# Attention probabilities transposed through VectorE blocks and a DRAM round trip, with scores three steps ahead, streamed per-phase weights and re-budgeted SBUF tags

A Trainium2 kernel in Tile, reviewed for correctness before it was run.

## The reference

~~~python
import numpy as np
import jax
import jax.numpy as jnp
def _softmax(x, axis=-1):
    return jax.nn.softmax(x, axis=axis)
def _gelu(x):
    return jax.nn.gelu(x, approximate=True)
def _silu(x):
    return jax.nn.silu(x)
def _sigmoid(x):
    return jax.nn.sigmoid(x)
def _layernorm(x, axis=-1, eps=1e-05):
    m = jnp.mean(x, axis=axis, keepdims=True)
    v = jnp.var(x, axis=axis, keepdims=True)
    return (x - m) / jnp.sqrt(v + eps)
def _scatter_add(tgt, idx, src, axis=0):
    return tgt.at[idx].add(src)
def _segment_sum(src, seg, n):
    return jax.ops.segment_sum(src, seg, n)
kernel_name = 'mk_recurrent_d1_jaxref_r8_f6554f'
def setup_inputs(seed: int=0):
    np.random.seed(seed)
    _w = jnp.asarray
    def _L0_attn_setup():
        import jax, jax.numpy as jnp
        import numpy as np
        B, L, D = (2, 256, 256)
        H, G, E = (16, 4, 128)
        KV = H // G
        OUT = D
        key = jax.random.key(seed)
        ks = jax.random.split(key, 12)
        s_in = 1.0 / np.sqrt(D)
        s_o = 1.0 / np.sqrt(H * E)
        return {'x': jax.random.normal(ks[0], (B, L, D), jnp.float32), 'Wq': jax.random.normal(ks[1], (D, H * E), jnp.float32) * s_in, 'bq': jnp.zeros((H * E,), jnp.float32), 'Wk': jax.random.normal(ks[2], (D, KV * E), jnp.float32) * s_in, 'bk': jnp.zeros((KV * E,), jnp.float32), 'Wv': jax.random.normal(ks[3], (D, KV * E), jnp.float32) * s_in, 'bv': jnp.zeros((KV * E,), jnp.float32), 'Wo': jax.random.normal(ks[4], (H * E, OUT), jnp.float32) * s_o, 'bo': jnp.zeros((OUT,), jnp.float32), 'gamma': jnp.ones((OUT,), jnp.float32), 'beta': jnp.zeros((OUT,), jnp.float32)}
    _L0_attn_in = _L0_attn_setup()
    def _L0_ffn_setup():
        import jax, jax.numpy as jnp
        import numpy as np
        HIDDEN = 256
        INTER = 1024
        BATCH, LOCAL_SEQ = (2, 512)
        key = jax.random.key(seed)
        k1, k2, k3 = jax.random.split(key, 3)
        h_shard = jax.random.normal(k1, (BATCH, LOCAL_SEQ, HIDDEN), dtype=jnp.float32)
        w_gate_up = jax.random.normal(k2, (2 * INTER, HIDDEN), dtype=jnp.float32) * 0.02
        w_down = jax.random.normal(k3, (HIDDEN, INTER), dtype=jnp.float32) * 0.02
        return {'h_shard': h_shard, 'w_gate_up': w_gate_up, 'w_down': w_down}
    _L0_ffn_in = _L0_ffn_setup()
    _d = {'L0_attn_x': _L0_attn_in['x'], 'L0_attn_Wq': _L0_attn_in['Wq'], 'L0_attn_bq': _L0_attn_in['bq'], 'L0_attn_Wk': _L0_attn_in['Wk'], 'L0_attn_bk': _L0_attn_in['bk'], 'L0_attn_Wv': _L0_attn_in['Wv'], 'L0_attn_bv': _L0_attn_in['bv'], 'L0_attn_Wo': _L0_attn_in['Wo'], 'L0_attn_bo': _L0_attn_in['bo'], 'L0_attn_gamma': _L0_attn_in['gamma'], 'L0_attn_beta': _L0_attn_in['beta'], 'L0_ffn_w_gate_up': _L0_ffn_in['w_gate_up'], 'L0_ffn_w_down': _L0_ffn_in['w_down']}
    _x0 = _d['L0_attn_x']
    _d['L0_attn_x'] = jax.random.normal(jax.random.fold_in(jax.random.key(seed), 1), (4, 512, 256), dtype=_x0.dtype)
    del _x0
    return _d
def reference(L0_attn_x, L0_attn_Wq, L0_attn_bq, L0_attn_Wk, L0_attn_bk, L0_attn_Wv, L0_attn_bv, L0_attn_Wo, L0_attn_bo, L0_attn_gamma, L0_attn_beta, L0_ffn_w_gate_up, L0_ffn_w_down):
    def _L0_attn_ref(x, Wq, bq, Wk, bk, Wv, bv, Wo, bo, gamma, beta):
        import jax, jax.numpy as jnp
        import numpy as np
        B, L, D = (2, 256, 256)
        H, G, E = (16, 4, 128)
        KV = H // G
        OUT = D
        b, l, _ = x.shape
        Q = (x @ Wq + bq).reshape(b, l, H, E)
        K = (x @ Wk + bk).reshape(b, l, KV, E)
        V = (x @ Wv + bv).reshape(b, l, KV, E)
        K = jnp.broadcast_to(K[:, :, None, :, :], (b, l, G, KV, E)).reshape(b, l, H, E)
        V = jnp.broadcast_to(V[:, :, None, :, :], (b, l, G, KV, E)).reshape(b, l, H, E)
        scores = jnp.einsum('blhe,bmhe->bhlm', Q, K) / np.sqrt(E).astype(np.float32)
        mask = jnp.triu(jnp.ones((l, l), jnp.float32), k=1) * -1000000000.0
        attn = jax.nn.softmax(scores + mask[None, None, :, :], axis=-1)
        ctx = jnp.einsum('bhlm,bmhe->blhe', attn, V).reshape(b, l, H * E)
        y = jax.nn.gelu(ctx @ Wo + bo, approximate=False)
        r = x + y
        mu = jnp.mean(r, axis=-1, keepdims=True)
        var = jnp.var(r, axis=-1, keepdims=True)
        return (r - mu) * jax.lax.rsqrt(var + 1e-05) * gamma + beta
    def _L0_ffn_ref(h_shard, w_gate_up, w_down):
        import jax, jax.numpy as jnp
        import numpy as np
        HIDDEN = 256
        INTER = 1024
        BATCH, LOCAL_SEQ = (2, 512)
        batch, local_seq, hidden = h_shard.shape
        gate_up = jnp.einsum('bsh,oh->bso', h_shard, w_gate_up)
        gate, up = jnp.split(gate_up, 2, axis=-1)
        h = jax.nn.silu(gate) * up
        out = jnp.einsum('bsi,hi->bsh', h, w_down)
        return out
    x = L0_attn_x
    xn = _layernorm(x, axis=-1)
    s = _L0_attn_ref(xn, L0_attn_Wq, L0_attn_bq, L0_attn_Wk, L0_attn_bk, L0_attn_Wv, L0_attn_bv, L0_attn_Wo, L0_attn_bo, L0_attn_gamma, L0_attn_beta)
    g = _silu(_L0_ffn_ref(xn, L0_ffn_w_gate_up, L0_ffn_w_down))
    x = x + s * g
    return x
_drawn_inputs = setup_inputs
def setup_inputs(seed=0):
    import zlib
    import numpy as np
    out = dict(_drawn_inputs(seed))
    spreads = {'L0_attn_bq': (0.0, 0.8),
     'L0_attn_bk': (0.0, 0.8),
     'L0_attn_bv': (0.0, 0.8),
     'L0_attn_bo': (0.0, 0.8),
     'L0_attn_gamma': (1.0, 0.6),
     'L0_attn_beta': (0.0, 0.8)}
    factors = {'L0_attn_Wq': 8.0,
     'L0_attn_Wk': 8.0,
     'L0_attn_Wv': 8.0,
     'L0_attn_Wo': 8.0,
     'L0_ffn_w_gate_up': 2.798}
    for name, (base, spread) in spreads.items():
        noise = np.random.default_rng([zlib.crc32(name.encode()), seed]).standard_normal(out[name].shape)
        drawn = base * np.exp(spread * noise) if base else spread * noise
        out[name] = jnp.asarray(drawn.astype(out[name].dtype))
    for name, factor in factors.items():
        out[name] = (out[name] * factor).astype(out[name].dtype)
    return out
~~~

## The kernel before

This version passed the check below.

~~~python
import math
from contextlib import ExitStack, contextmanager, nullcontext
import concourse.bass as bass
import concourse.tile as tile
from concourse import mybir
from concourse.bass import ds, ts
from concourse.masks import make_identity
from concourse._compat import with_exitstack
F32 = mybir.dt.float32
F32R = mybir.dt.float32r
AF = mybir.ActivationFunctionType
ALU = mybir.AluOpType
PSUM = bass.MemoryType.PSUM
DRAM = bass.MemoryType.DRAM
P = 128
EPS = 1e-5
S = 32
MASK = -1e9
HIGHEST = 3.4028235e38
TUNE = {'a0': 0.119, 'a1': 0.3, 's0': 0.673, 's1': 0.335, 't0': 0.293, 't1': 0.231, 'w0': 0.519, 'w1': 0.5, 'o0': -0.076, 'o1': 0.537, 'gelu_at': (0, 1), 'gelu_pos': 0.0, 'fin_g': 1, 'fin_pos': 0.616, 'gelu_behind': 'ctx', 'qd': (1, 2, 1, 0), 'l0': 0.295, 'l1': 0.095, 'l2': 0.234, 'end': {'tab': -1.229, 'T1': 0.136, 'W1': 0.362, 'T0': 0.1, 'W0': 1.019, 'Ob': 0.072, 'Obs': 0.05, 'O1': 0.6, 'O1s': 0, 'O0': 1.0199999999999998, 'key': 'ctx', 'keyb': 'pT', 'G3': 0.1, 'F3': 0.101, 'Gb': 0.5, 'Fb': 0.65, 'vec': True}}
@with_exitstack
def kernel_body(
    ctx: ExitStack,
    tc: tile.TileContext,
    x: bass.AP,
    wq: bass.AP,
    bqT: bass.AP,
    wk: bass.AP,
    bkT: bass.AP,
    wv: bass.AP,
    bvT: bass.AP,
    wo: bass.AP,
    bo: bass.AP,
    gamma: bass.AP,
    beta: bass.AP,
    wguT: bass.AP,
    wdT: bass.AP,
    out: bass.AP,
):
    nc = tc.nc
    B, L, D = x.shape
    E = bqT.shape[0]
    H = bqT.shape[1]
    KV = bkT.shape[1]
    G = H // KV
    INTER = wdT.shape[0]
    NT = L // P
    ND = D // P
    NI = INTER // P
    assert E == P and L == 512 and KV * E == 512 and G == 4 and ND == 2
    SCALE = 1.0 / math.sqrt(E)
    const = ctx.enter_context(tc.tile_pool(name="const", bufs=1))
    work = ctx.enter_context(tc.tile_pool(name="work", bufs=2))
    psum = ctx.enter_context(tc.tile_pool(name="psum", bufs=2, space=PSUM))
    dram = ctx.enter_context(tc.tile_pool(name="dram", bufs=1, space=DRAM))
    latest = {}
    @contextmanager
    def behind(*keys):
        with ExitStack() as stack:
            for k in keys:
                for ins in latest[k]:
                    stack.enter_context(tc.issue_after(ins.ins))
            yield
    def pair(tag, bufs, name, n=512):
        return work.tile([P, 2, n], F32R, tag=tag, bufs=bufs, name=name)
    def split_psum(dst, src, bias=None):
        hi, lo = dst[:, 0], dst[:, 1]
        if bias is None:
            first = nc.scalar.copy(hi, src)
            second = nc.vector.tensor_tensor(lo, src, hi.bitcast(F32), ALU.subtract)
        else:
            first = nc.scalar.activation(hi, src, AF.Identity, bias=bias)
            second = nc.vector.scalar_tensor_tensor(lo, src, bias, hi.bitcast(F32), ALU.add, ALU.subtract)
        return first, second
    def product(out_ap, lhs, rhs, first, last, **kw):
        nc.tensor.matmul(out_ap, lhs[0], rhs[0], start=first, stop=False, **kw)
        nc.tensor.matmul(out_ap, lhs[0], rhs[1], start=False, stop=False, **kw)
        nc.tensor.matmul(out_ap, lhs[1], rhs[0], start=False, stop=last, **kw)
    mhalf = const.tile([P, NT], F32, name="mhalf")
    nc.gpsimd.memset(mhalf, -0.5)
    warm = const.tile([P, 1], F32, name="warm")
    nc.scalar.activation(warm, mhalf[:, 0:1], AF.Silu)
    def split_sbuf(dst, src, hi_on, lo_on):
        if hi_on is nc.scalar:
            nc.scalar.copy(dst[0], src)
        else:
            hi_on.tensor_scalar(dst[0], src, 1.0, 1.0, ALU.mult, ALU.mult)
        lo_on.tensor_tensor(dst[1], src, dst[0].bitcast(F32), ALU.subtract)
    def load_w(name, views, hi_on=None, lo_on=None):
        st = work.tile([P, 1024], F32, tag="stage", bufs=2, name=f"st_{name}")
        at = 0
        for v in views:
            n = math.prod(v.shape[1:])
            dst = st[:, ds(at, n)]
            if len(v.shape) == 3:
                dst = dst.rearrange("p (a n) -> p a n", a=v.shape[1])
            nc.sync.dma_start(dst, v)
            at += n
        w = work.tile([P, 2, 1024], F32R, tag="w", bufs=10, name=f"w_{name}")
        n = 512
        for k in range(1024 // n):
            split_sbuf(
                (w[:, 0, ts(k, n)], w[:, 1, ts(k, n)]), st[:, ts(k, n)], hi_on or nc.gpsimd, lo_on or nc.gpsimd
            )
        return w
    p_tiles = [const.tile([P, NT, L], F32, name=f"p{k}") for k in range(2)]
    def clear(p, n):
        for t in range(NT - 1):
            nc.gpsimd.memset(p[:, t, ds(n - P + (t + 1) * S, P - (t + 1) * S)], 0.0)
    def load_x(b):
        if b < 2:
            t = work.tile([P, NT, D], F32, tag="xT", bufs=2, name=f"x_{b}")
        else:
            t = p_tiles[0][:, ts(b - 2, 2)].rearrange("p a n -> p (a n)").rearrange("p (t d) -> p t d", d=D)
        if b > 0:
            nc.sync.dma_start(t, x[b].rearrange("(t p) d -> p t d", p=P))
        return t
    gu_v = wguT.rearrange("(c p) (u f) -> c p u f", p=P, u=2)
    wd_v = wdT.rearrange("(f p) n -> p f n", p=P)
    wq_v = wq.rearrange("(c p) (r g e) -> c g p r e", p=P, r=G, g=KV)
    wo_v = wo.rearrange("(r g e) n -> g e r n", r=G, g=KV)
    xs = {0: load_x(0)}
    st_first = work.tile([P, ND, 2, 2, P], F32, tag="stage", bufs=2, name="st_gu0")
    def load_first(f):
        for c in range(ND):
            nc.sync.dma_start(st_first[:, c, :, f], gu_v[c][:, :, ts(f, P)])
    for t in range(0, NT, 2):
        for k in range(2):
            nc.sync.dma_start(xs[0][:, t + k], x[0, ts(t + k, P)])
        load_first(t // 2)
    w_first = work.tile([P, 2, 1024], F32R, tag="w", bufs=10, name="w_gu0")
    def split_first(f, lo_on=None):
        v = w_first.rearrange("p s (c u f n) -> p s c u f n", c=ND, u=2, f=2)
        for c in range(ND):
            split_sbuf((v[:, 0, c, :, f], v[:, 1, c, :, f]), st_first[:, c, :, f], nc.scalar, lo_on or nc.gpsimd)
    ident = const.tile([P, P], F32, name="ident")
    make_identity(nc, ident)
    warm_up = psum.tile([P, P], F32, tag="y0", bufs=1, name="warm_up")
    for _ in range(16):
        nc.tensor.transpose(warm_up, ident, ident)
    mv = const.tile([P, B, NT, 2], F32, name="mv")
    rstd = const.tile([P, B, NT], F32, name="rstd")
    def moments(dst, src, name):
        st = work.tile([P, nc.vector.BN_STATS_DIM], F32, tag="st", bufs=4, name=name)
        nc.vector.bn_stats(st, src)
        nc.vector.bn_aggr(dst, st)
    def inverse_root(dst, var):
        nc.vector.tensor_scalar(dst, var, EPS, 1.0, ALU.add, ALU.mult)
        nc.gpsimd.tensor_tensor(dst, dst, mhalf[:, : dst.shape[1]], ALU.pow)
    def stats(b, t0, t1):
        for t in range(t0, t1):
            moments(mv[:, b, t], xs[b][:, t], f"st_{b}_{t}")
        inverse_root(rstd[:, b, t0:t1], mv[:, b, t0:t1, 1])
    xT_dram = [dram.tile([P, ND, 2, L], F32, tag=f"xT{b}", name=f"xT_dram_{b}") for b in range(B)]
    fin_dram = [dram.tile([P, NT, 3, D], F32, tag=f"fin{b}", name=f"fin_dram_{b}") for b in range(B)]
    def normed(b, t):
        xn = work.tile([P, D], F32, tag="xn", bufs=2, name=f"xn_{b}_{t}")
        nc.vector.tensor_scalar(
            xn, xs[b][:, t], mv[:, b, t, 0:1], rstd[:, b, t : t + 1], ALU.subtract, ALU.mult
        )
        nc.sync.dma_start(fin_dram[b][:, t, 0], xn)
        return xn
    xT = {}
    def transposed(b, t):
        if t == 0:
            xT[b] = [pair("pt", 4, f"xT_{b}_{c}") for c in range(ND)]
        xn = [normed(b, t), normed(b, t + 1)]
        pt = psum.tile([P, ND, 2, P], F32, tag="t", bufs=2, name=f"pxt_{b}_{t}")
        for c in range(ND):
            for k in range(2):
                nc.tensor.transpose(pt[:, c, k], xn[k][:, ts(c, P)], ident)
        for c in range(ND):
            dst = xT[b][c][:, :, ds(t * P, 2 * P)]
            latest["xT"] = split_psum(dst, pt[:, c].rearrange("p k q -> p (k q)"))
        if t + 2 == NT:
            for c in range(ND):
                nc.sync.dma_start(xT_dram[b][:, c], xT[b][c].bitcast(F32))
    def reload(b):
        xT[b] = [pair("xT", 2, f"xT_{b}_{c}_again") for c in range(ND)]
        for c in range(ND):
            nc.sync.dma_start(xT[b][c].bitcast(F32), xT_dram[b][:, c])
    def x_pair(b, c):
        return xT[b][c][:, 0], xT[b][c][:, 1]
    stats(0, 0, 1)
    stats(0, 1, 2)
    stats(0, 2, 3)
    stats(0, 3, 4)
    transposed(0, 0)
    split_first(0)
    transposed(0, 2)
    split_first(1)
    wgu = [w_first]
    mask = const.tile([P, L], F32, name="mask")
    nc.gpsimd.memset(mask, 0.0)
    for r in range(G):
        nc.gpsimd.affine_select(
            out=mask[ts(r, S), ds(L - S, S)],
            in_=mask[ts(r, S), ds(L - S, S)],
            compare_op=ALU.is_ge,
            fill=MASK / SCALE,
            base=0,
            pattern=[[-1, S]],
            channel_multiplier=1,
        )
    for s in range(1, 4):
        with behind("xT"):
            wgu.append(
                load_w(
                    f"gu{s}",
                    [gu_v[c][:, :, ts(s, 256)] for c in range(ND)],
                    nc.scalar,
                    nc.gpsimd if s == 2 else nc.vector,
                )
            )
    for b in range(1, B):
        xs[b] = load_x(b)
    wd = [load_w(f"d{s}", [wd_v[:, ts(s, 4)]]) for s in range(2)]
    bq_sb = const.tile([P, H], F32, name="bq_sb")
    bk_sb = const.tile([P, KV], F32, name="bk_sb")
    bv_sb = const.tile([P, KV], F32, name="bv_sb")
    bo_sb = const.tile([P, D], F32, name="bo_sb")
    gb_sb = work.tile([P, 2, D], F32, tag="q0", bufs=2, name="gb_sb")
    gamma_sb, beta_sb = gb_sb[:, 0], gb_sb[:, 1]
    nc.sync.dma_start(gamma_sb, gamma.partition_broadcast(P))
    nc.sync.dma_start(beta_sb, beta.partition_broadcast(P))
    nc.sync.dma_start(bk_sb, bkT)
    nc.sync.dma_start(bq_sb, bqT)
    nc.sync.dma_start(bv_sb, bvT)
    nc.sync.dma_start(bo_sb, bo.partition_broadcast(P))
    ff_tags = [("s", 2), ("s", 2), ("t", 2), ("t", 2), ("mm", 1), ("c", 1)]
    def h_tiles(b):
        if b % 2 == 0 or b + 1 == B:
            for k in range(2 if b % 2 == 0 else 1):
                t = work.tile([P, G, 2, L], F32R, tag="q", bufs=2, name=f"hq_{b}_{k}")
                yield from (t[:, r] for r in range(G))
        else:
            yield from (pair("k", 4, f"hk_{b}_{k}") for k in range(4))
        if b % 2:
            yield from (pair("v", 5, f"hv_{b}_{k}") for k in range(4))
    n_ff = 0
    places = None
    inner = {}
    def gate_up(b, f):
        nonlocal n_ff, places
        ps = []
        w = wgu[f // 2]
        for u in range(2):
            tags = ff_tags if b + 1 < B else ff_tags[:4]
            tag, bufs = tags[n_ff % len(tags)]
            n_ff += 1
            ps.append(psum.tile([P, L], F32, tag=tag, bufs=bufs, name=f"pg_{b}_{f}_{u}"))
        parts = 2 if (b, f) == (0, 0) else 1
        n = L // parts
        for m in range(parts):
            for u in range(2):
                for c in range(ND):
                    at = c * 512 + u * 256 + (f % 2) * P
                    hi, lo = x_pair(b, c)
                    product(
                        ps[u][:, ts(m, n)],
                        (w[:, 0, ds(at, P)], w[:, 1, ds(at, P)]),
                        (hi[:, ts(m, n)], lo[:, ts(m, n)]),
                        m == 0 and c == 0,
                        c == ND - 1,
                        skip_group_check=parts > 1,
                    )
        h = work.tile([P, L], F32, tag="ctx", bufs=2, name=f"h_{b}_{f}")
        nc.scalar.activation(h, ps[0], AF.Silu)
        nc.vector.tensor_tensor(h, h, ps[1], ALU.mult)
        if f == 0:
            places = h_tiles(b)
        hT = next(places)
        nc.scalar.copy(hT[:, 0], h)
        nc.vector.tensor_tensor(hT[:, 1], h, hT[:, 0].bitcast(F32), ALU.subtract)
        inner[b, f] = hT
    def down(b, t):
        pd = psum.tile([P, D], F32, tag=f"y{t % 2}", bufs=1, name=f"pd_{b}_{t}")
        for f in range(NI):
            hT = inner[b, f][:, :, ts(t, P)]
            w = wd[f // 4][:, :, ts(f % 4, D)]
            product(pd, (hT[:, 0], hT[:, 1]), (w[:, 0], w[:, 1]), f == 0, f == NI - 1)
        g = work.tile([P, 3, D], F32, tag="gate", bufs=2, name=f"gate_{b}_{t}")
        latest.setdefault("gate", []).append(nc.scalar.activation(g[:, 0], pd, AF.Silu))
        eng = nc.gpsimd if b + 1 < B else nc.vector
        eng.tensor_tensor(g[:, 1], g[:, 0], gamma_sb, ALU.mult)
        eng.tensor_tensor(g[:, 2], g[:, 0], beta_sb, ALU.mult)
        eng.tensor_tensor(g[:, 2], g[:, 2], xs[b][:, t], ALU.add)
        nc.sync.dma_start(fin_dram[b][:, t, 1:], g[:, 1:])
    kT, vv, qT, probs, pT, ctxT = {}, {}, {}, {}, {}, {}
    wqs, wos = {}, {}
    q0, k0 = {}, {}
    banks = ["mm", "c"]
    def free_bank():
        banks.append(banks.pop(0))
        return banks[-1]
    def whole(dst, t):
        nc.gpsimd.tensor_tensor(dst, t[:, 0].bitcast(F32), t[:, 1].bitcast(F32), ALU.add)
    def keys(b, g):
        pk = psum.tile([P, L], F32, tag=free_bank(), bufs=1, name=f"pk_{b}_{g}")
        for c in range(ND):
            at = c * 512 + g * E
            product(pk, (wk_sb[:, 0, ds(at, E)], wk_sb[:, 1, ds(at, E)]), x_pair(b, c), c == 0, c == ND - 1)
        k = pair("k", 4, f"kT_{b}_{g}")
        split_psum(k, pk, bk_sb[:, g : g + 1])
        kT[b, g] = k
        k0[b, g] = work.tile([P, P], F32, tag="k0", bufs=2, name=f"k0_{b}_{g}")
        whole(k0[b, g], k[:, :, :P])
    def values(b, t):
        pv = psum.tile([P, KV * E], F32, tag=free_bank(), bufs=1, name=f"pv_{b}_{t}")
        for c in range(ND):
            xp = x_pair(b, c)
            product(
                pv,
                (xp[0][:, ts(t, P)], xp[1][:, ts(t, P)]),
                (wv_sb[:, 0, ts(c, 512)], wv_sb[:, 1, ts(c, 512)]),
                c == 0,
                c == ND - 1,
            )
        v = pair("v", 5, f"v_{b}_{t}")
        split_psum(v, pv)
        vv[b, t] = v
    def queries(b, g, r):
        h = r * KV + g
        pq = psum.tile([P, L], F32, tag=free_bank(), bufs=1, name=f"pq_{b}_{h}")
        w = wqs[g]
        for c in range(ND):
            at = c * 512 + r * E
            product(pq, (w[:, 0, ds(at, E)], w[:, 1, ds(at, E)]), x_pair(b, c), c == 0, c == ND - 1)
        if r == 0:
            qT[b, g] = work.tile([P, 2, L // S, G, S], F32R, tag="q", bufs=2, name=f"qT_{b}_{g}")
            q0[b, g] = work.tile([P, NT, G, S], F32, tag="q0", bufs=2, name=f"q0_{b}_{g}")
        q = qT[b, g][:, :, :, r]
        split_psum(q, pq.rearrange("p (t n) -> p t n", n=S), bq_sb[:, h : h + 1])
        whole(q0[b, g][:, :, r], q[:, :, :NT])
    def scores(b, g, i, t):
        n = (i + 1) * P
        seen = i * P + (t + 1) * S
        k = kT[b, g]
        if t == 0:
            if (b, g, i) in steps[-3:]:
                p = work.tile([P, NT, n], F32, tag="w", bufs=10, name=f"p_{b}_{g}_{i}")
                clear(p, n)
            else:
                p = p_tiles[steps.index((b, g, i)) % 2][:, :, L - n :]
            least = work.tile([P, NT], F32, tag="least", bufs=3, name=f"least_{b}_{g}_{i}")
            total = work.tile([P, NT], F32, tag="total", bufs=3, name=f"total_{b}_{g}_{i}")
            probs[b, g, i] = p, least, total
        p, least, total = probs[b, g, i]
        r = t
        ps = psum.tile([P, L], F32, tag="s", bufs=2, name=f"ps_{b}_{g}_{i}_{t}")
        if i == 0:
            q = q0[b, g][:, t].rearrange("p r n -> p (r n)")
            nc.tensor.matmul(ps[:, :seen], q, k0[b, g][:, :seen], start=True, stop=True)
        else:
            q = qT[b, g][:, :, i * NT + t].rearrange("p s r n -> p s (r n)")
            product(
                ps[:, :seen],
                (q[:, 0], q[:, 1]),
                (k[:, 0, :seen], k[:, 1, :seen]),
                True,
                True,
            )
        pr = p[:, t, :seen]
        nc.vector.tensor_tensor_reduce(
            pr,
            ps[:, :seen],
            mask[:, L - seen :],
            scale=-SCALE,
            scalar=HIGHEST,
            op0=ALU.add,
            op1=ALU.min,
            accum_out=least[:, r : r + 1],
        )
        with behind("gate") if (b, g, i) == (0, 0, 0) else nullcontext():
            exp = nc.scalar.activation(
                pr,
                pr,
                AF.Exp,
                bias=least[:, r : r + 1],
                scale=-1.0,
                accum_out=total[:, r : r + 1],
            )
        if r == 0:
            latest["exp"] = []
        latest["exp"].append(exp)
        if (b, g) == (B - 1, KV - 1):
            latest[f"exp{i}"] = latest["exp"]
        latest["dve"] = [nc.vector.reciprocal(total[:, r : r + 1], total[:, r : r + 1])]
        latest["pool"] = [nc.gpsimd.tensor_scalar(pr, pr, total[:, r : r + 1], 1.0, ALU.mult, ALU.mult)]
    def transposed_probs(b, g, i, j):
        p = probs[b, g, i][0]
        pt = psum.tile([P, G, NT, S], F32, tag="t", bufs=2, name=f"pt_{b}_{g}_{i}_{j}")
        for t in range(NT):
            nc.tensor.transpose(pt[:, :, t], p[:, t, ts(j, P)], ident)
        t = pair("pt", 4, f"pT_{b}_{g}_{i}_{j}")
        latest["pT"] = split_psum(t, pt.rearrange("p r t n -> p (r t n)"))[:1]
        pT[b, g, i, j] = t
    def weighted(b, g, i, j):
        if j == 0:
            tag = "mm" if (b, g, i) == steps[-1] else "c"
            ctxT[b, g, i] = psum.tile([P, G * P], F32, tag=tag, bufs=1, name=f"pc_{b}_{g}_{i}")
        pc = ctxT[b, g, i]
        t = pT.pop((b, g, i, j))
        v = vv[b, j][:, :, ts(g, E)]
        product(pc, (v[:, 0], v[:, 1]), (t[:, 0], t[:, 1]), j == 0, j == i)
        if j == i:
            c = pair("stage" if (b, g, i) == steps[-1] else "ctx", 2, f"ctxT_{b}_{g}_{i}")
            latest["ctx"] = split_psum(c, pc, bv_sb[:, g : g + 1])[:1]
            ctxT[b, g, i] = c
    acc, ys = {}, {}
    mv2 = const.tile([P, B, NT, 2], F32, name="mv2")
    def projected(b, g, i, r):
        first = g == 0 and r == 0 and i < 2
        if first:
            acc[b, i] = psum.tile([P, 2, D], F32, tag=f"y{i}", bufs=1, name=f"py_{b}_{i}")
        py = acc[b, i % 2][:, i // 2]
        c = ctxT[b, g, i]
        product(
            py,
            (c[:, 0, ts(r, P)], c[:, 1, ts(r, P)]),
            (wos[g][:, 0, ts(r, D)], wos[g][:, 1, ts(r, D)]),
            first,
            g == KV - 1 and r == G - 1,
            skip_group_check=True,
        )
        if g == KV - 1 and r == G - 1:
            if b not in ys:
                ys[b] = work.tile([P, NT, D], F32, tag="stage", bufs=2, name=f"y_{b}")
            nc.vector.tensor_tensor(ys[b][:, i], py, bo_sb, ALU.add)
    def activated(b, tiles):
        t0, t1 = min(tiles), max(tiles) + 1
        nc.scalar.activation(ys[b][:, t0:t1], ys[b][:, t0:t1], AF.Gelu)
    fin = {}
    def load_fin(b, t, tag="gate"):
        fin[b, t] = work.tile([P, 3, D], F32, tag=tag, bufs=2, name=f"fin_{b}_{t}")
        nc.sync.dma_start(fin[b, t], fin_dram[b][:, t])
    def finished(b, t, last):
        y = ys[b][:, t]
        f = fin.pop((b, t))
        (nc.vector if last else nc.gpsimd).tensor_tensor(y, y, f[:, 0], ALU.add)
        moments(mv2[:, b, t], y, f"st2_{b}_{t}")
        rs = work.tile([P, 1], F32, tag="rs2", name=f"rs2_{b}_{t}")
        inverse_root(rs, mv2[:, b, t, 1:2])
        nc.vector.scalar_tensor_tensor(y, y, mv2[:, b, t, 0:1], f[:, 1], ALU.subtract, ALU.mult)
        nc.vector.scalar_tensor_tensor(y, y, rs, f[:, 2], ALU.mult, ALU.add)
        nc.sync.dma_start(out[b].rearrange("(t p) d -> t p d", p=P)[t], y)
    for b in range(1, B):
        with behind("xT"):
            stats(b, 0, NT)
    wk_sb = load_w("k", [wk.rearrange("(c p) n -> p c n", p=P)])
    wv_sb = load_w("v", [wv.rearrange("(c p) n -> p c n", p=P)])
    def load_group(g, half=None):
        if half != 1:
            wqs[g] = load_w(f"q{g}", [wq_v[c, g] for c in range(ND)])
        if half != 0:
            wos[g] = load_w(f"o{g}", [wo_v[g]])
    load_group(0)
    steps = []
    for b in range(B):
        for g in range(KV):
            order = range(NT)
            if (b, g) == (B - 1, KV - 1):
                order = reversed(order)
            steps += [(b, g, i) for i in order]
    for b in range(B):
        for f in range(NI):
            gate_up(b, f)
            if b > 0 and f < NT:
                down(b - 1, f)
            if b + 1 < B:
                if f in (3, 5):
                    transposed(b + 1, f - 3)
                if b + 2 == B and f == NI - 1:
                    reload(0)
            elif f == 1:
                keys(0, 0)
            elif f < 2:
                pass
            elif f < 6:
                queries(0, 0, f - 2)
            elif f == 6:
                values(0, 0)
            else:
                keys(0, 1)
    for t in range(NT):
        down(B - 1, t)
    for p in p_tiles:
        clear(p, L)
    for r in range(G):
        scores(0, 0, 0, r)
        if r > 1:
            keys(0, r)
    values(0, 1)
    banks = ["mm"]
    load_group(1)
    def ahead(b, g, n):
        if g == 0 and n + 1 < NT and (b, n) != (0, 0):
            yield values, (b, n + 1)
        dist = TUNE.get("qd", (1, 1, 1, 1))
        mine = range(sum(dist[:n]), sum(dist[: n + 1]))
        if g + 1 < KV:
            for r in mine:
                yield queries, (b, g + 1, r)
        elif b + 1 < B:
            if n == 0:
                reload(b + 1)
            yield keys, (b + 1, n)
            for r in mine:
                yield queries, (b + 1, 0, r)
            if n == NT - 1:
                yield values, (b + 1, 0)
    def load_group_behind(g, half):
        with behind("pool"):
            load_group(g, half)
    def finished_behind(b, t):
        with behind("pool", "dve"):
            finished(b, t, False)
    def activated_behind(b, tiles):
        with behind(TUNE.get("gelu_behind", "ctx")):
            activated(b, tiles)
    for s, (b, g, i) in enumerate(steps[:-2]):
        n = s % NT
        chunks = []
        for m, (f, a) in enumerate(ahead(b, g, n)):
            pos = TUNE.get("a0", 0.01) + TUNE.get("a1", 0.3) * m
            chunks.append((min(pos, -1.0) if f is queries and n == NT - 1 else pos, f, a))
        for r in range(G):
            if s + 4 < len(steps):
                chunks.append((TUNE.get("s0", 0.05) + TUNE.get("s1", 0.17) * r, scores, steps[s + 1] + (r,)))
            elif s + 4 == len(steps):
                for m in range(1, 4):
                    chunks.append((TUNE.get("l0", 0.05) + TUNE.get("l1", 0.17) * r + TUNE.get("l2", 0.1) * m, scores, steps[s + m] + (r,)))
        for j in range(i + 1):
            chunks.append((TUNE.get("t0", 0.2) + TUNE.get("t1", 0.4) * j / (i + 1), transposed_probs, (b, g, i, j)))
            chunks.append((TUNE.get("w0", 0.45) + TUNE.get("w1", 0.5) * j / (i + 1), weighted, (b, g, i, j)))
        if s > 0:
            for r in range(G):
                chunks.append((TUNE.get("o0", 0.1) + TUNE.get("o1", 0.12) * r, projected, steps[s - 1] + (r,)))
        if b > 0:
            if (g, n) == TUNE.get("gelu_at", (0, NT - 1)):
                chunks.append((TUNE.get("gelu_pos", 0.0), activated_behind, (b - 1, range(NT))))
                chunks.append((0.2, load_fin, (b - 1, 0)))
            elif g == TUNE.get("fin_g", 1):
                if n + 1 < NT:
                    chunks.append((0.2, load_fin, (b - 1, n + 1)))
                chunks.append((TUNE.get("fin_pos", 0.7), finished_behind, (b - 1, n)))
        if b == 0 and g + 2 < KV and n in (1, 2):
            chunks.append((0.9, load_group_behind, (g + 2, n - 1)))
        for _, f, a in sorted(chunks, key=lambda c: c[0]):
            f(*a)
    third, before, s1, s0 = steps[-4:]
    for m, st in enumerate((third, before, s1, s0)):
        load_fin(B - 1, st[2], ("gate", "xT")[m // 2])
    def table():
        with behind(*(f"exp{i}" for i in range(NT))):
            nc.scalar.activation(warm, mhalf[:, 0:1], AF.Gelu)
    def activated_last(t, key):
        with behind(key):
            activated(B - 1, [t])
    E_ = TUNE.get("end", {})
    chunks = [(E_.get("tab", -1.0), table, ())]
    for j in range(s1[2] + 1):
        chunks.append((E_.get("T1", 0.0), transposed_probs, s1 + (j,)))
        chunks.append((E_.get("W1", 0.3), weighted, s1 + (j,)))
    for j in range(s0[2] + 1):
        chunks.append((E_.get("T0", 0.1), transposed_probs, s0 + (j,)))
        chunks.append((E_.get("W0", 0.4), weighted, s0 + (j,)))
    for r in range(G):
        chunks.append((E_.get("Ob", 0.2) + E_.get("Obs", 0.05) * r, projected, before + (r,)))
        chunks.append((E_.get("O1", 0.6) + E_.get("O1s", 0.0) * r, projected, s1 + (r,)))
        chunks.append((E_.get("O0", 0.7), projected, s0 + (r,)))
    key = E_.get("key", "exp0")
    chunks.append((E_.get("G3", 0.15), activated_last, (third[2], key)))
    chunks.append((E_.get("F3", 0.16), finished, (B - 1, third[2], False)))
    chunks.append((E_.get("Gb", 0.5), activated_last, (before[2], E_.get("keyb", "exp0"))))
    chunks.append((E_.get("Fb", 0.65), finished, (B - 1, before[2], False)))
    for _, f, a in sorted(chunks, key=lambda c: c[0]):
        f(*a)
    for _, _, t in (s1, s0):
        activated(B - 1, [t])
        finished(B - 1, t, E_.get("vec", True) or t == s0[2])
def kernel(
    L0_attn_x,
    L0_attn_Wq,
    L0_attn_bq,
    L0_attn_Wk,
    L0_attn_bk,
    L0_attn_Wv,
    L0_attn_bv,
    L0_attn_Wo,
    L0_attn_bo,
    L0_attn_gamma,
    L0_attn_beta,
    L0_ffn_w_gate_up,
    L0_ffn_w_down,
):
    import numpy as _np
    import concourse.bacc as _bacc
    from concourse.bass_utils import run_bass_kernel_spmd as _run
    given = {
        "x": L0_attn_x,
        "wq": L0_attn_Wq,
        "bqT": _np.asarray(L0_attn_bq).reshape(-1, P).T,
        "wk": L0_attn_Wk,
        "bkT": _np.asarray(L0_attn_bk).reshape(-1, P).T,
        "wv": L0_attn_Wv,
        "bvT": _np.asarray(L0_attn_bv).reshape(-1, P).T,
        "wo": L0_attn_Wo,
        "bo": L0_attn_bo,
        "gamma": L0_attn_gamma,
        "beta": L0_attn_beta,
        "wguT": _np.asarray(L0_ffn_w_gate_up).T,
        "wdT": _np.asarray(L0_ffn_w_down).T,
    }
    nc = _bacc.Bacc("TRN2", target_bir_lowering=False, num_devices=1, dynamic_dma_scratch_size=1024)
    arrays, args = {}, []
    for name, a in given.items():
        a = _np.ascontiguousarray(a)
        arrays[f"in_{name}_dram"] = a
        args.append(
            nc.dram_tensor(f"in_{name}_dram", a.shape, mybir.dt.from_np(a.dtype), kind="ExternalInput").ap()
        )
    shape = arrays["in_x_dram"].shape
    args.append(nc.dram_tensor("out_0_dram", shape, F32, kind="ExternalOutput").ap())
    with tile.TileContext(nc, schedule_with_timeline_sim=True) as tc:
        kernel_body(tc, *args)
    r = _run(nc, [arrays], core_ids=[0])
    return r.results[0]["out_0_dram"]
~~~

## The change

The change takes most probability transposes off TensorE. For blocks with `i > 0` outside the last three steps, VectorE transposes 32×32 blocks, a DRAM round trip rearranges the partitions, and the result is split into high and low parts directly from SBUF. To hide that latency, scores run `AHEAD = 3` steps in front of the weighted sums, and small first-block buffers `p_first` are added. To make room, the q and o weights are kept split in DRAM and reloaded per batch, the key tag shrinks to two slots, and the FFN's hidden tiles are spread over the `k` and `xT` tags.

~~~diff
--- before.py
+++ after.py
@@ -15,8 +15,9 @@
 P = 128
 EPS = 1e-5
 S = 32
 MASK = -1e9
+AHEAD = 3
 HIGHEST = 3.4028235e38
 TUNE = {'a0': 0.119, 'a1': 0.3, 's0': 0.673, 's1': 0.335, 't0': 0.293, 't1': 0.231, 'w0': 0.519, 'w1': 0.5, 'o0': -0.076, 'o1': 0.537, 'gelu_at': (0, 1), 'gelu_pos': 0.0, 'fin_g': 1, 'fin_pos': 0.616, 'gelu_behind': 'ctx', 'qd': (1, 2, 1, 0), 'l0': 0.295, 'l1': 0.095, 'l2': 0.234, 'end': {'tab': -1.229, 'T1': 0.136, 'W1': 0.362, 'T0': 0.1, 'W0': 1.019, 'Ob': 0.072, 'Obs': 0.05, 'O1': 0.6, 'O1s': 0, 'O0': 1.0199999999999998, 'key': 'ctx', 'keyb': 'pT', 'G3': 0.1, 'F3': 0.101, 'Gb': 0.5, 'Fb': 0.65, 'vec': True}}
 @with_exitstack
 def kernel_body(
@@ -103,8 +104,9 @@
                 (w[:, 0, ts(k, n)], w[:, 1, ts(k, n)]), st[:, ts(k, n)], hi_on or nc.gpsimd, lo_on or nc.gpsimd
             )
         return w
     p_tiles = [const.tile([P, NT, L], F32, name=f"p{k}") for k in range(2)]
+    p_first = [const.tile([P, NT, P], F32, name=f"pf{k}") for k in range(2)]
     def clear(p, n):
         for t in range(NT - 1):
             nc.gpsimd.memset(p[:, t, ds(n - P + (t + 1) * S, P - (t + 1) * S)], 0.0)
     def load_x(b):
@@ -152,8 +154,9 @@
             moments(mv[:, b, t], xs[b][:, t], f"st_{b}_{t}")
         inverse_root(rstd[:, b, t0:t1], mv[:, b, t0:t1, 1])
     xT_dram = [dram.tile([P, ND, 2, L], F32, tag=f"xT{b}", name=f"xT_dram_{b}") for b in range(B)]
     fin_dram = [dram.tile([P, NT, 3, D], F32, tag=f"fin{b}", name=f"fin_dram_{b}") for b in range(B)]
+    w_dram = {(k, g): dram.tile([P, 2, 1024], F32, tag=f"w{k}{g}", name=f"w_dram_{k}{g}") for k in "qo" for g in range(KV)}
     def normed(b, t):
         xn = work.tile([P, D], F32, tag="xn", bufs=2, name=f"xn_{b}_{t}")
         nc.vector.tensor_scalar(
             xn, xs[b][:, t], mv[:, b, t, 0:1], rstd[:, b, t : t + 1], ALU.subtract, ALU.mult
@@ -233,9 +236,9 @@
             for k in range(2 if b % 2 == 0 else 1):
                 t = work.tile([P, G, 2, L], F32R, tag="q", bufs=2, name=f"hq_{b}_{k}")
                 yield from (t[:, r] for r in range(G))
         else:
-            yield from (pair("k", 4, f"hk_{b}_{k}") for k in range(4))
+            yield from (pair(("k", "xT")[k % 2], 2, f"hk_{b}_{k}") for k in range(4))
         if b % 2:
             yield from (pair("v", 5, f"hv_{b}_{k}") for k in range(4))
     n_ff = 0
     places = None
@@ -299,9 +302,9 @@
         pk = psum.tile([P, L], F32, tag=free_bank(), bufs=1, name=f"pk_{b}_{g}")
         for c in range(ND):
             at = c * 512 + g * E
             product(pk, (wk_sb[:, 0, ds(at, E)], wk_sb[:, 1, ds(at, E)]), x_pair(b, c), c == 0, c == ND - 1)
-        k = pair("k", 4, f"kT_{b}_{g}")
+        k = pair("k", 2, f"kT_{b}_{g}")
         split_psum(k, pk, bk_sb[:, g : g + 1])
         kT[b, g] = k
         k0[b, g] = work.tile([P, P], F32, tag="k0", bufs=2, name=f"k0_{b}_{g}")
         whole(k0[b, g], k[:, :, :P])
@@ -321,9 +324,9 @@
         vv[b, t] = v
     def queries(b, g, r):
         h = r * KV + g
         pq = psum.tile([P, L], F32, tag=free_bank(), bufs=1, name=f"pq_{b}_{h}")
-        w = wqs[g]
+        w = wqs[b * KV + g]
         for c in range(ND):
             at = c * 512 + r * E
             product(pq, (w[:, 0, ds(at, E)], w[:, 1, ds(at, E)]), x_pair(b, c), c == 0, c == ND - 1)
         if r == 0:
@@ -339,8 +342,10 @@
         if t == 0:
             if (b, g, i) in steps[-3:]:
                 p = work.tile([P, NT, n], F32, tag="w", bufs=10, name=f"p_{b}_{g}_{i}")
                 clear(p, n)
+            elif i == 0:
+                p = p_first[(b * KV + g) % 2]
             else:
                 p = p_tiles[steps.index((b, g, i)) % 2][:, :, L - n :]
             least = work.tile([P, NT], F32, tag="least", bufs=3, name=f"least_{b}_{g}_{i}")
             total = work.tile([P, NT], F32, tag="total", bufs=3, name=f"total_{b}_{g}_{i}")
@@ -384,11 +389,41 @@
             latest["exp"] = []
         latest["exp"].append(exp)
         if (b, g) == (B - 1, KV - 1):
             latest[f"exp{i}"] = latest["exp"]
-        latest["dve"] = [nc.vector.reciprocal(total[:, r : r + 1], total[:, r : r + 1])]
-        latest["pool"] = [nc.gpsimd.tensor_scalar(pr, pr, total[:, r : r + 1], 1.0, ALU.mult, ALU.mult)]
+        if t == G - 1:
+            latest["dve"] = [nc.vector.reciprocal(total, total)]
+            for k in range(NT):
+                normalized(b, g, i, k)
+    def normalized(b, g, i, t):
+        p, _, total = probs[b, g, i]
+        pr = p[:, t, : i * P + (t + 1) * S]
+        latest["pool"] = [nc.gpsimd.tensor_scalar(pr, pr, total[:, t : t + 1], 1.0, ALU.mult, ALU.mult)]
+        if moved(b, g, i):
+            if t == 0:
+                turned[b, g, i] = work.tile([P, NT, i + 1, NT, S], F32, tag="w", bufs=10, name=f"pu_{b}_{g}_{i}")
+            u = turned[b, g, i]
+            nc.vector.transpose(u[:, :, :, t], p[:, t].rearrange("p (j c k) -> p c j k", c=NT, k=S))
+    def moved(b, g, i):
+        return i > 0 and (b, g, i) not in steps[-3:]
+    def exchanged(b, g, i):
+        u = turned.pop((b, g, i)).rearrange("p c j t n -> p (c j t n)")
+        n = (i + 1) * P
+        d = dram.tile([G, S, NT, n], F32, tag="pd", bufs=3, name=f"pd_{b}_{g}_{i}")
+        nc.sync.dma_start(d.rearrange("r k c n -> (r k) (c n)"), u)
+        w = work.tile([P, G, n], F32, tag="w", bufs=10, name=f"pw_{b}_{g}_{i}")
+        for c in range(NT):
+            nc.sync.dma_start(w[ts(c, S)], d[:, :, c].rearrange("r k n -> k r n"))
+        placed[b, g, i] = w
     def transposed_probs(b, g, i, j):
+        if moved(b, g, i):
+            src = placed[b, g, i][:, :, ts(j, P)]
+            t = pair("pt", 4, f"pT_{b}_{g}_{i}_{j}")
+            hi, lo = (t[:, k].rearrange("p (r n) -> p r n", r=G) for k in range(2))
+            nc.scalar.copy(hi, src)
+            (nc.gpsimd if j % 2 else nc.vector).tensor_tensor(lo, src, hi.bitcast(F32), ALU.subtract)
+            pT[b, g, i, j] = t
+            return
         p = probs[b, g, i][0]
         pt = psum.tile([P, G, NT, S], F32, tag="t", bufs=2, name=f"pt_{b}_{g}_{i}_{j}")
         for t in range(NT):
             nc.tensor.transpose(pt[:, :, t], p[:, t, ts(j, P)], ident)
@@ -417,9 +452,9 @@
         c = ctxT[b, g, i]
         product(
             py,
             (c[:, 0, ts(r, P)], c[:, 1, ts(r, P)]),
-            (wos[g][:, 0, ts(r, D)], wos[g][:, 1, ts(r, D)]),
+            (wos[b * KV + g][:, 0, ts(r, D)], wos[b * KV + g][:, 1, ts(r, D)]),
             first,
             g == KV - 1 and r == G - 1,
             skip_group_check=True,
         )
@@ -448,14 +483,20 @@
         with behind("xT"):
             stats(b, 0, NT)
     wk_sb = load_w("k", [wk.rearrange("(c p) n -> p c n", p=P)])
     wv_sb = load_w("v", [wv.rearrange("(c p) n -> p c n", p=P)])
-    def load_group(g, half=None):
-        if half != 1:
-            wqs[g] = load_w(f"q{g}", [wq_v[c, g] for c in range(ND)])
-        if half != 0:
-            wos[g] = load_w(f"o{g}", [wo_v[g]])
-    load_group(0)
+    def load_group(kind, ph):
+        b, g = divmod(ph, KV)
+        to = wqs if kind == "q" else wos
+        if b == 0:
+            views = [wq_v[c, g] for c in range(ND)] if kind == "q" else [wo_v[g]]
+            to[ph] = load_w(f"{kind}{g}", views)
+            nc.sync.dma_start(w_dram[kind, g], to[ph].bitcast(F32))
+        else:
+            to[ph] = work.tile([P, 2, 1024], F32R, tag="w", bufs=10, name=f"w_{kind}_{b}_{g}")
+            nc.sync.dma_start(to[ph].bitcast(F32), w_dram[kind, g])
+    load_group("q", 0)
+    load_group("o", 0)
     steps = []
     for b in range(B):
         for g in range(KV):
             order = range(NT)
@@ -481,38 +522,43 @@
             elif f == 6:
                 values(0, 0)
             else:
                 keys(0, 1)
+    placed, turned = {}, {}
     for t in range(NT):
         down(B - 1, t)
     for p in p_tiles:
         clear(p, L)
+    for p in p_first:
+        clear(p, P)
+    load_group("q", 1)
     for r in range(G):
         scores(0, 0, 0, r)
-        if r > 1:
-            keys(0, r)
     values(0, 1)
     banks = ["mm"]
-    load_group(1)
+    for i in range(1, AHEAD):
+        for r in range(G):
+            scores(0, 0, i, r)
+            if i == AHEAD - 1 and r % 2:
+                queries(0, 1, r // 2)
+        exchanged(0, 0, i)
     def ahead(b, g, n):
         if g == 0 and n + 1 < NT and (b, n) != (0, 0):
             yield values, (b, n + 1)
-        dist = TUNE.get("qd", (1, 1, 1, 1))
-        mine = range(sum(dist[:n]), sum(dist[: n + 1]))
-        if g + 1 < KV:
-            for r in mine:
-                yield queries, (b, g + 1, r)
-        elif b + 1 < B:
-            if n == 0:
-                reload(b + 1)
-            yield keys, (b + 1, n)
-            for r in mine:
-                yield queries, (b + 1, 0, r)
-            if n == NT - 1:
-                yield values, (b + 1, 0)
-    def load_group_behind(g, half):
-        with behind("pool"):
-            load_group(g, half)
+        ph = b * KV + g
+        if n == NT - 1:
+            if ph + 2 < B * KV:
+                yield keys, divmod(ph + 2, KV)
+                for r in range(2):
+                    yield queries, (*divmod(ph + 2, KV), r)
+        if n == 0 and ph + 1 < B * KV:
+            for r in range(2, G):
+                yield queries, (*divmod(ph + 1, KV), r)
+        if g == KV - 1 and b + 1 < B and n == NT - 1:
+            yield values, (b + 1, 0)
+    def load_group_behind(kind, ph):
+        with behind("pool") if ph < KV else nullcontext():
+            load_group(kind, ph)
     def finished_behind(b, t):
         with behind("pool", "dve"):
             finished(b, t, False)
     def activated_behind(b, tiles):
@@ -522,15 +568,15 @@
         n = s % NT
         chunks = []
         for m, (f, a) in enumerate(ahead(b, g, n)):
             pos = TUNE.get("a0", 0.01) + TUNE.get("a1", 0.3) * m
-            chunks.append((min(pos, -1.0) if f is queries and n == NT - 1 else pos, f, a))
-        for r in range(G):
-            if s + 4 < len(steps):
-                chunks.append((TUNE.get("s0", 0.05) + TUNE.get("s1", 0.17) * r, scores, steps[s + 1] + (r,)))
-            elif s + 4 == len(steps):
-                for m in range(1, 4):
-                    chunks.append((TUNE.get("l0", 0.05) + TUNE.get("l1", 0.17) * r + TUNE.get("l2", 0.1) * m, scores, steps[s + m] + (r,)))
+            chunks.append((pos, f, a))
+        if s + AHEAD < len(steps):
+            step = steps[s + AHEAD]
+            for r in range(G):
+                chunks.append((TUNE["s0"] + TUNE["s1"] * r, scores, step + (r,)))
+            if moved(*step):
+                chunks.append((1.9, exchanged, step))
         for j in range(i + 1):
             chunks.append((TUNE.get("t0", 0.2) + TUNE.get("t1", 0.4) * j / (i + 1), transposed_probs, (b, g, i, j)))
             chunks.append((TUNE.get("w0", 0.45) + TUNE.get("w1", 0.5) * j / (i + 1), weighted, (b, g, i, j)))
         if s > 0:
@@ -543,10 +589,15 @@
             elif g == TUNE.get("fin_g", 1):
                 if n + 1 < NT:
                     chunks.append((0.2, load_fin, (b - 1, n + 1)))
                 chunks.append((TUNE.get("fin_pos", 0.7), finished_behind, (b - 1, n)))
-        if b == 0 and g + 2 < KV and n in (1, 2):
-            chunks.append((0.9, load_group_behind, (g + 2, n - 1)))
+        ph = b * KV + g
+        if n == 1 and ph + 1 < B * KV:
+            chunks.append((0.9, load_group_behind, ("o", ph + 1)))
+        if n == 0 and ph + 2 < B * KV:
+            chunks.append((0.9, load_group_behind, ("q", ph + 2)))
+        if n == 1 and g == KV - 2 and b + 1 < B:
+            chunks.append((0.9, reload, (b + 1,)))
         for _, f, a in sorted(chunks, key=lambda c: c[0]):
             f(*a)
     third, before, s1, s0 = steps[-4:]
     for m, st in enumerate((third, before, s1, s0)):
~~~

## The check

The check is the build for the chip, then a run in the instruction-level simulator with its race detector on. The run must end, and the outputs must be finite and agree with the reference within bounds. The ways it can end:

A. it passes
B. a data race: two accesses to the same memory (SBUF, PSUM or DRAM) that nothing orders, a PSUM bank conflict among them
C. a semaphore race: a wait that different increments can meet, or an increment or clear that is not ordered with a wait and can change what the wait sees
D. deadlock or hang: instructions wait on each other for ever, whether the build finds the cycle, the simulator stops, or the run times out
E. NaN or inf turns up in an output or on the way
F. wrong values: finite, but they differ from the reference by more than the check allows
G. a read of memory that was never written or still holds another tile's data, or an access out of bounds
H. the build refuses the kernel: no space, an operand or instruction that the hardware rules do not allow, or a check of the builder such as low-precision accumulation
I. the chip stops the program with an error

## The review, before the run

**SBUF space.** `p_first` adds 2×2048 = 4096 bytes per partition. Tag `k` going from 4 to 2 slots frees 8192. The new `w` tiles need at most 8192 bytes (`[P, NT, i + 1, NT, S]` and `[P, G, n]` at i = 3), which is the slot size. Space is safe.

**Transposed layout.** `u[32r+k, c, j, t, n]` holds `p[32r+n, t, 128j+32c+k]`. After the DRAM trip, `w[32c+k, r, (j t n)]` matches the old `(r t n)` order. Columns beyond `seen` are zeroed by `clear` for `p_tiles` and `p_first`. Safe.

**DRAM round trips.** `w_dram` and `pd` are Tile tiles, so write-before-read is ordered for them. Safe.

**PSUM.** Tags are unchanged: s 2, t 2, mm, c, y0, y1, eight banks in all. Safe.

**Tag `k`, attention phase.** `keys` for phase ph+2 is emitted at n = 3 of phase ph. By then the scores of phase ph have all been emitted, since they run three steps ahead. Two slots suffice.

**Tag `w`, attention phase.** In steady state the live tiles are at most wk, wv, two q, two o, up to three `pw` and one `pu`, which is ten of ten. This is tight, but each release depends on earlier work.

**Tag `q` and `reload`.** `reload(b+1)` comes after the last use of `xT[b]`, which is the queries of g = 3 emitted at g = 2, n = 0. Safe.

**Tag `xT`, FFN phase (least trusted).** The line is `pair(("k", "xT")[k % 2], 2, f"hk_{b}_{k}")`. With B = 4 this branch runs only for b = 1. It makes hk_1_0 (`k`), hk_1_1 (`xT`), hk_1_2 (`k`) and hk_1_3 (`xT`).

Tag `xT` has two slots, and `load_x` already fills both: `if b < 2: t = work.tile([P, NT, D], F32, tag="xT", bufs=2, ...)` holds x_0 and x_1. Those tiles do not die after the layer norm. `down(b, t)` still reads them in `eng.tensor_tensor(g[:, 2], g[:, 2], xs[b][:, t], ALU.add)`.

Slots are taken in the order x_0, x_1, hk_1_1, hk_1_3:
- hk_1_1 needs x_0 released, that is, `down(0, 3)` finished. `down(0, ·)` reads only batch-0 hidden tiles, so the scheduler can run it while hk_1_1's write waits. This stalls but resolves.
- hk_1_3 needs either x_1 or hk_1_1 released. The last readers of both are in `down(1, ·)`.
- Every `down(1, t)` accumulates `for f in range(NI)` over `inner[1, f]`, and `inner[1, 3]` is hk_1_3. The add that reads x_1 comes after the Silu of that finished accumulation.

So hk_1_3's first write waits for x_1 or hk_1_1, both wait for `down(1, ·)`, and `down(1, ·)` waits for hk_1_3. Reordering cannot break this cycle, because it consists of data dependences and slot ownership. The previous version put all four tiles in a four-slot `k` tag, empty at that point, and had no such edge. Both `xT` slots are free only after `down(1, 3)`, and the `reload(0)` at b = 2, f = 7 comes after it.

Tile discovers a slot deadlock while building, so no simulation would start.

**Other doubts.** `nc.vector.transpose` on four-dimensional patterns could be refused by the builder. That check would come at trace time, before scheduling, and is the main alternative.

**Numerics.** The new split subtracts from SBUF rather than PSUM, with the same arithmetic. No concern.

Chances: A 3%, B 1%, C 0%, D 90%, E 0%, F 1%, G 1%, H 4%, I 0%.

Forecast: D

## The result

The version deadlocked.

~~~text
DeadlockException: Deadlock detected!
Tile hk_1_3_698 (needed by I-699, InstTensorCopy from kernel.py::276) is waiting for a slot of tag 'xT' of pool 'work' (bufs=2); all of that tag's slots are held by hk_1_1_596, x_1_225.
Tile pd_1_2_966 (needed by I-967, InstMatmult from kernel.py::77) is waiting for a slot of tag 'y0' of pool 'psum' (bufs=1); all of that tag's slots are held by pd_1_0_866.
Tile pd_1_3_1016 (needed by I-1017, InstMatmult from kernel.py::77) is waiting for a slot of tag 'y1' of pool 'psum' (bufs=1); all of that tag's slots are held by pd_1_1_916.
Tile pg_3_3_0_1337 (needed by I-1339, InstMatmult from kernel.py::77) is waiting for a slot of tag 't' of pool 'psum' (bufs=2); all of that tag's slots are held by pg_3_1_0_1213, pg_3_1_1_1214.
Tile h_3_1_1227 (needed by I-1228, InstActivation from kernel.py::271) is waiting for a slot of tag 'ctx' of pool 'work' (bufs=2); all of that tag's slots are held by h_1_3_695, h_3_0_1176.
Tile hq_3_0_1179 (needed by I-1180, InstTensorCopy from kernel.py::276) is waiting for a slot of tag 'q' of pool 'work' (bufs=2); all of that tag's slots are held by hq_2_0_863, hq_2_1_1081.
Tile pg_3_4_0_1397 (needed by I-1399, InstMatmult from kernel.py::77) is waiting for a slot of tag 's' of pool 'psum' (bufs=2); all of that tag's slots are held by pg_3_2_0_1275, pg_3_2_1_1276.
Tile st_q3_2216 (needed by I-2217, InstDMACopy from kernel.py::98) is waiting for a slot of tag 'stage' of pool 'work' (bufs=2); all of that tag's slots are held by st_o1_1931, st_q2_1848.
If the tiles on a line above must be live at the same time, raise bufs= for their tag or give some of them another tag.
  line 676, in kernel: with tile.TileContext(nc, schedule_with_timeline_sim=True) as tc:
~~~

## The repair

A later version passed the same check. Against the failing version:

~~~diff
--- before.py
+++ after.py
@@ -237,9 +237,9 @@
                 t = work.tile([P, G, 2, L], F32R, tag="q", bufs=2, name=f"hq_{b}_{k}")
                 yield from (t[:, r] for r in range(G))
         else:
-            yield from (pair(("k", "xT")[k % 2], 2, f"hk_{b}_{k}") for k in range(4))
+            yield from (pair("k", 3, f"hk_{b}_{k}") for k in range(3))
         if b % 2:
-            yield from (pair("v", 5, f"hv_{b}_{k}") for k in range(4))
+            yield from (pair("v", 5, f"hv_{b}_{k}") for k in range(5))
     n_ff = 0
     places = None
     inner = {}
@@ -303,7 +303,7 @@
         for c in range(ND):
             at = c * 512 + g * E
             product(pk, (wk_sb[:, 0, ds(at, E)], wk_sb[:, 1, ds(at, E)]), x_pair(b, c), c == 0, c == ND - 1)
-        k = pair("k", 2, f"kT_{b}_{g}")
+        k = pair("k", 3, f"kT_{b}_{g}")
         split_psum(k, pk, bk_sb[:, g : g + 1])
         kT[b, g] = k
         k0[b, g] = work.tile([P, P], F32, tag="k0", bufs=2, name=f"k0_{b}_{g}")
~~~

## Which parts matter

Each of these was run through the same check:

- only the part of the repair at lines 240 to 242 (from `yield from (pair(("k", "xT")[k % 2], 2, f"hk_{b}_{k}") for k in range(`) of the failing version: was refused by the build ("AssertionError: In a pool, same tags must have the same bufs, align_bytes and offset, but bufs 2 != 3 or align_bytes 32 != 32 or offset None != None for k /   line 677, in kernel: kernel_body(tc, *args) /   line 517, in kernel_body: keys(0, 0)")
- only the part of the repair at lines 306 to 306 (from `k = pair("k", 2, f"kT_{b}_{g}")`) of the failing version: was refused by the build ("AssertionError: In a pool, same tags must have the same bufs, align_bytes and offset, but bufs 3 != 2 or align_bytes 32 != 32 or offset None != None for k /   line 677, in kernel: kernel_body(tc, *args) /   line 517, in kernel_body: keys(0, 0)")

## Why

**The fault.** The cause is one line in `h_tiles`: `yield from (pair(("k", "xT")[k % 2], 2, f"hk_{b}_{k}") for k in range(4))`. It gives tag `xT`, which has two slots, to tiles that must live beside `x_1`, while `x_0` and `x_1` already hold both slots. Those two come from `t = work.tile([P, NT, D], F32, tag="xT", bufs=2, name=f"x_{b}")`.

The branch runs for b = 1 only. b = 0 and b = 2 are even, and b = 3 satisfies `b + 1 == B`. `gate_up(1, f)` takes one tile per f, so hk_1_1 (f = 1) and hk_1_3 (f = 3) use `xT`.

**Code order.** The first writes in tag `xT` are x_0, x_1, hk_1_1, hk_1_3. After them come the `down(1, t)` calls, made inside the b = 2 iteration by `down(b - 1, f)`. The waiter, hk_1_3, therefore stands before the instructions that would release either holder.

**The cycle.**
- hk_1_1 takes the slot of x_0, whose last readers are in `down(0, ·)`. The hidden tiles those calls read are all of batch 0. The tool message confirms this step, because it lists hk_1_1 as a holder.
- hk_1_3 then needs hk_1_1 or x_1 to be released.
- hk_1_1 is an operand of every `down(1, t)`, through `for f in range(NI)` over `inner[b, f]`.
- x_1 is read last by `eng.tensor_tensor(g[:, 2], g[:, 2], xs[b][:, t], ALU.add)` in `down(1, t)`. That add uses the Silu of the finished accumulation.
- The accumulation needs f = 3, which is hk_1_3.

Both holders wait for hk_1_3, and hk_1_3 waits for one of them. The first line of the message says this: hk_1_3 waits for `xT`, "held by hk_1_1_596, x_1_225". The waiting write is `nc.scalar.copy(hT[:, 0], h)`.

**The other lines of the message.** Most follow from that cycle:
- pd_1_0 and pd_1_1 hold `y0` and `y1` because their sums lack f = 3, so pd_1_2 and pd_1_3 wait.
- With `y0` and `y1` held, `down(2, ·)` cannot run. hq_2_0 and hq_2_1 keep tag `q`, and hq_3_0 waits.
- h_1_3 and h_3_0 cannot be copied out and hold both `ctx` slots, so h_3_1 waits.
- The pg_3 tiles then keep the `t` and `s` banks.

The `stage` line for st_q3 concerns attention weights, later in the code. Its own chain is not printed.

**The repair.** `for k in range(3)` on tag `k` and `for k in range(5)` on tag `v` place the eight tiles of b = 1 as 3 + 5. No hidden tile uses `xT` any more. The edge from hk_1_3 to x_1 is gone, so this is a cure. For b = 3 the tag-`q` tile supplies four, so the longer `v` generator is drawn only four times.

The change to `k = pair("k", 3, f"kT_{b}_{g}")` keeps the tag consistent. Each part alone was refused because "same tags must have the same bufs". Two `k` slots with five `v` slots would hold only seven of the eight tiles, so `k` at 3 follows from the count. The third slot costs 4096 bytes per partition. Against the version before, `k` then frees exactly what `p_first` takes (2 × 2048 bytes).

**Not settled.** Whether four `k` slots would still have fitted is not run. Whether two `k` slots would have served the attention phase alone is also not run.

## On a chip

The build stopped with the exception, so no program existed that a chip could run. The cycle lies in data dependences and slot ownership in the code, so a program that kept those waits could never finish; the Trainium skill's "Debugging Trainium Hangs" page lists an unsatisfiable set of dependencies or waits among the usual causes of a kernel-level hang. Dropping the wait would let hk_1_3 overwrite x_1 or hk_1_1 before `down(1, ·)` reads them, which the code shows but no run does.

## The review in hindsight

The forecast was right, and the cause it named is the first line of the tool's message. The deciding step was listing the first four tiles of tag `xT` in order of first write: "Slots are taken in the order x_0, x_1, hk_1_1, hk_1_3". It then asked what releases each holder.

It followed x_1 past the layer norm to its last reader, the add in `down`. It also separated the wait that resolves (hk_1_1 on x_0, through `down(0, ·)`) from the one that cannot (hk_1_3, through `inner[1, 3]`). The message bears out both halves, since hk_1_1 holds a slot and hk_1_3 does not.

Its main alternative, a refusal of `nc.vector.transpose` on the four-dimensional patterns, did not occur. That line is untouched in the version that passed.

One line was thinner than the rest: "This is tight, but each release depends on earlier work" for tag `w`. It counts ten of ten without tracing the releases. The later version passed with that tag unchanged, so nothing went wrong there, but the line was asserted and not worked out.

## What to carry to other kernels

When a change moves tiles to an existing tag to save space, list every tile of that tag in order of first write, with the last reader of each. If a new tile needs a slot whose holders are released only by work that reads the new tile, no reordering helps. A buffer loaded early can have a very late reader, as x_1 does in the residual add of `down`. When the number of slots of a tag changes, change it at every place that allocates the tag, since the build refuses a mismatch.
